# A change to a kernel

A Trainium2 kernel in raw Bass. Each change is traced through the code before it is run; then its result is given, and at the end why.

## The inputs

From the reference program:

~~~python
kernel_name = 'mk_decoder_preln_d1_seqx_r2_f2cef7'
~~~

The reference program's inputs, by name, type and shape:

~~~text
x: float32 [8, 224, 512]
ctx_1024: float32 [8, 750, 512]
mask_1x1xSxS2_fk0: float32 [1, 1, 224, 750]
L0_attn_qkv_w: float32 [1536, 512]
L0_attn_proj_w: float32 [512, 512]
L0_attn_proj_b: float32 [512]
L0_attn_curvature: float32 [1, 4, 1, 1]
L0_xattn_Wq: float32 [512, 512]
L0_xattn_bq: float32 [512]
L0_xattn_Wk: float32 [512, 512]
L0_xattn_bk: float32 [512]
L0_xattn_Wv: float32 [512, 512]
L0_xattn_bv: float32 [512]
L0_xattn_Wo: float32 [512, 512]
L0_xattn_bo: float32 [512]
L0_ffn_w_q: float32 [512, 2048]
L0_ffn_bn_gamma: float32 [2048]
L0_ffn_bn_beta: float32 [2048]
L0_ffn_keys: float32 [8, 128, 2, 128]
L0_ffn_down_embed: float32 [16384, 512]
L0_ffn_up_embed: float32 [16384, 512]
~~~

## The kernel

This version passes the check below. Parts that the changes do not touch are left out, as marked.

~~~python
from contextlib import ExitStack
import concourse.bass as bass
from concourse import mybir
F32 = mybir.dt.float32
U32 = mybir.dt.uint32
ALU = mybir.AluOpType
ACT = mybir.ActivationFunctionType
AX_X = mybir.AxisListType.X
B, S, D = 8, 224, 512
SC = 750
H, HD = 16, 32
N_SDPA, N_HYP, N_COS = 6, 4, 6
N_DOT = N_SDPA + N_COS
HEADS = (*range(N_SDPA), *range(N_SDPA + N_HYP, H), *range(N_SDPA, N_SDPA + N_HYP))
P = 128
KC = D // P
TT = 112
NT = S // TT
CT, NC = 125, SC // 125
# ... lines 20 to 22 left out
HYW = TT + S
LN_EPS = 1e-5
NEG = -3.0e38
SQRT_HD = float(HD) ** 0.5
def spread(ap, axis, n):
    ap = ap.unsqueeze(axis)
    shape = list(ap.shape)
    shape[axis] = n
    return ap.to_broadcast(shape)
class Steps:
    def __init__(self, sem, per):
        self.sem, self.per = sem, per
    def at(self, b, n):
        return b * self.per + n
def self_units():
    return ([(t, h) for t in range(NT) for h in range(N_DOT)]
            + [(t, h) for t in range(NT) for h in range(N_DOT, H)])
UNITS = self_units()
N_SDOT = NT * N_DOT
SELF_QUADS = [UNITS[u][:1] + (UNITS[u][1] // 4,) for u in range(0, NU, 4)]
NQ = NU // 4
TURNS = [0]
for turn_tile, _ in SELF_QUADS:
    TURNS.append(TURNS[-1] + turn_tile + 1)
QKV_ORDER = (0, 1, 3, 4, 2, 5)
N_NORM = N_COS + N_HYP
AHEAD_TILES = (B - 1) * S // P // 2 * 2
EDGE = (B - 1) * S - AHEAD_TILES * P
NRING, NLAST, NSELF = 6, 8, 12
ROOT_AT, LN_AT = 0, 4
RECIP_AT = {10: 0, 12: 1, 14: 2, 18: 4, 20: 3, 22: 5}
LAST_ROUND = N_SDOT // 4
FRONT_PE = {(0, 1): [("qkv_half", 0)], (0, 3): [("qkv_rest", 0), ("qkv", 1)], (1, 1): [("qkv", 2)], (2, 0): [("qkv", 3)],
            (3, 0): [("qkv", 4)], (3, 2): [("keys", 0)], (4, 0): [("qkv", 5)], (4, 2): [("keys", 1)], (5, 0): [("keys", 2)],
            (5, 1): [("turn_qk", 0)], (5, 2): [("turn_qk", 1)], (5, 3): [("turn_qk", 2)], (6, 0): [("keys", 3)],
            (6, 1): [("turn_qk", 3)], (6, 2): [("turn_qk", 4)], (6, 3): [("turn_qk", 5)], (7, 0): [("keys", 4)],
            (7, 3): [("keys", 5)]}
FRONT_DVE = {(1, 0): [("rotate", 0)], (1, 3): [("rotate", 1)], (1, 4): [("add_squares", 0), ("rotate", 2)],
             (2, 3): [("add_squares", 1), ("rotate", 3)], (2, 4): [("add_squares", 2)],
             (3, 3): [("add_squares", 3), ("close_sums", 0)], (4, 3): [("factors", 0)],
             (4, 4): [("scale_qk", 0), ("scale_qk", 1)], (5, 3): [("scale_qk", 2), ("scale_qk", 3)],
             (5, 4): [("keys_turned", 0)], (6, 4): [("keys_turned", 1)]}
FRONT_ACT = {(3, 0): ("values", 0), (3, 2): ("keys_out", 0), (4, 0): ("values", 1), (4, 2): ("keys_out", 1),
             (5, 0): ("keys_out", 2), (5, 1): ("turned", 0), (5, 3): ("turned", 2), (6, 0): ("keys_out", 3),
# ... lines 67 to 72 stand in the diff
            return ctx.enter_context(nc.sbuf_tensor(name, shape, dt))
        def sem(name):
            return ctx.enter_context(nc.semaphore(name))
        def steps(name, per):
            return Steps(sem(name), per)
        acc_flat = acc[:].rearrange("p n d -> p (n d)")
        xn_flat = xn_all[:].rearrange("p n d -> p (n d)")
        xt_flat = xn_t[:].rearrange("p c n -> p (c n)")
        w_qkv = acc_flat[:, 0:3 * KC * D].rearrange("p (c n) -> p c n", c=KC)
        x_in = acc_flat[0:TT, 3 * KC * D:3 * KC * D + NT * D].rearrange("p (t d) -> p t d", t=NT)
        w_proj, w_q, w_k = (xn_flat[:, i * KC * D:(i + 1) * KC * D].rearrange("p (c n) -> p c n", c=KC) for i in range(3))
        v_s = xn_flat[0:TT, 3 * KC * D:3 * KC * D + NT * D].rearrange("p (t d) -> p t d", t=NT)
        ctx_t = xt_flat[:, 0:KC * SC].rearrange("p (c n) -> p c n", c=KC)
        qk = xt_flat[0:TT, KC * SC:KC * SC + 2 * NT * (D + P)].rearrange("p (r n) -> p r n", r=2 * NT)
        rot_at = KC * SC + 2 * NT * (D + P)
        rot = xt_flat[0:TT, rot_at:rot_at + 3 * D].rearrange("p (i d) -> p i d", i=3)
        keys_t = w_in[:].rearrange("p (c n) -> p c n", c=KC + 1)
        w_v = sb("w_v", [P, KC, D])
        w_o = sb("w_o", [P, KC, D])
        proj_b = sb("proj_b", [P, D])
        bv = sb("bv", [P, D])
        bo = sb("bo", [P, D])
        bq = sb("bq", [P, KC])
        bk = sb("bk", [P, KC])
        rot_cos = sb("rot_cos", [TT, NT, HD])
        rot_sin = sb("rot_sin", [TT, NT, HD])
        curv = sb("curv", [P, N_HYP])
        mask = sb("mask", [TT, NT, SC])
        mask_bias = sb("mask_bias", [TT, NT, SC])
        ident = sb("ident", [P, P])
        causal = sb("causal", [TT, S])
        minus_half = sb("minus_half", [TT, NT])
        half = sb("half", [TT, 2 * NT * N_NORM])
        neg_curv = sb("neg_curv", [P, N_HYP])
        inv_curv = sb("inv_curv", [P, N_HYP])
        root_inv_curv = sb("root_inv_curv", [P, N_HYP])
        ones = sb("ones", [TT, 1])
        norm_add = sb("norm_add", [TT, N_NORM])
        factor = sb("factor", [TT, 2 * NT, H])
        k_t = sb("k_t", [P, KC, SC])
        v_c = sb("v_c", [CT, NC, D])
        x_b = sb("x_b", [TT, NT, D])
        x_n = sb("x_n", [TT, NT, D])
        act_t = sb("act_t", [P, KC, S])
# ... lines 117 to 127 left out
        x2_n = flat[:, 0:NT * D].rearrange("p (t d) -> p t d", t=NT)
# ... lines 129 to 132 left out
        squares = rot[:, 0:2, N_SDPA * HD:D]
# ... lines 134 to 141 left out
        x1 = sb("x1", [TT, NT, D])
# ... lines 143 to 204 left out
        v_done = steps("v_done", NC)
        v_ready = steps("v_ready", NC)
# ... lines 207 to 246 left out
        last = B - 1
# ... lines 248 to 270 left out
        def _(sp):
            def weight(dst, src, loaded):
                sp.dma_start(dst[:], src.rearrange("(c p) n -> p c n", p=P)).then_inc(loaded, 16)
            def next_inputs(b):
# ... lines 275 to 277 left out
                sp.wait_ge(v_done.sem, v_done.at(b, NC))
# ... lines 279 to 286 left out
            def experts_in():
# ... lines 288 to 300 left out
                for half in range(2):
                    first_w = a["ffn_wq"].rearrange("(c p) (f n) -> f p c n", p=P, n=P)[bass.ds(half * HF, 1)]
                    sp.dma_start(w_in[:, half * KC * P:(half + 1) * KC * P].rearrange("p (c n) -> p c n", c=KC),
                                 first_w.rearrange("o p c n -> (o p) c n")).then_inc(first_w_in, 16)
                for half in range(2):
                    first_k = a["keys_t"].rearrange("p (f n) -> f p n", n=NK)[bass.ds(half * HF, 1)]
# ... lines 307 to 316 left out
            for part in range(3):
                cols = slice(part * D, (part + 1) * D)
# ... lines 319 to 338 left out
        def _(pe):
# ... lines 340 to 346 left out
            def qkv(b, n, part=None):
# ... lines 348 to 359 left out
                for kc in {None: range(KC), 0: range(KC // 2), 1: range(KC // 2, KC)}[part]:
                    mm = nc.tensor.matmul(rows_bank(b, n)[0:TT, :], act_t[:, kc, t * TT:(t + 1) * TT],
                                          w_qkv[:, kc, third * D:(third + 1) * D],
# ... lines 363 to 389 left out
            def turn_qk(b, g):
# ... lines 391 to 401 left out
                for c in range(KC if r < 2 else 2):
                    src = qk[:, 2 * t + r, c * P:(c + 1) * P] if r < 2 else qk[:, 2 * t + c, D:D + P]
                    mm = nc.tensor.transpose(qk_bank(b, g)[:, c * TT:(c + 1) * TT], src, ident[0:TT, 0:TT])
                mm.then_inc(qk_tr.sem, 1)
            def front(b, q, place):
                if b is None:
                    return
                for stage, part in FRONT_PE.get((q, place), ()):
# ... lines 410 to 419 left out
            def hyp_scores(b, t):
# ... lines 421 to 423 left out
                for c in (KC - 1, KC):
                    for hh in range(N_HYP):
                        rows = head_rows_of(hh)
                        mm = nc.tensor.matmul(bank[hh][0:TT, 0:nk], q_s[rows, c, t * TT:(t + 1) * TT],
                                              keys_t[rows, c, 0:nk], start=(c == KC - 1), stop=(c == KC))
# ... lines 429 to 441 left out
            def values_group(b, j, prev, parts=range(KC)):
                if parts[0] == 0:
                    if j == 0:
                        pe.wait_ge(k_ready.sem, k_ready.at(b, 7))
                    elif j == 1 and prev is not None:
                        pe.wait_ge(x2_ready.sem, x2_ready.at(prev, NT))
                    else:
                        pe.wait_ge(v_ready.sem, v_ready.at(b, j))
                for kc in parts:
                    mm = nc.tensor.matmul(ps_y[0:CT, :], ctx_t[:, kc, j * CT:(j + 1) * CT], w_v[:, kc, :],
                                          start=(kc == 0), stop=(kc == KC - 1))
                if parts[-1] == KC - 1:
                    mm.then_inc(v_done.sem, 1)
# ... lines 455 to 463 left out
            def self_scores(b, s):
# ... lines 465 to 470 left out
                for i in range(4):
                    rows = head_rows_of(i)
                    mm = nc.tensor.matmul(bank[i][0:TT, 0:nk], q_s[rows, c, t * TT:(t + 1) * TT],
                                          keys_t[rows, c, 0:nk], start=True, stop=True)
# ... lines 475 to 492 left out
                else:
                    pe.wait_ge(k_ready.sem, k_ready.at(b, 2 * KC))
                for j in range(t + 1):
                    for i in range(4):
                        h = 4 * c + i
                        mm = nc.tensor.matmul(out_rows(i), v_s[:, j, h * HD:(h + 1) * HD],
                                              prob_s[:, s % 2, j, i, :], start=(j == 0), stop=(j == t))
                mm.then_inc(pv_done.sem, 1)
            def cross_scores(b, q, part):
                t, c = q % NT, q // NT
                if part == 1 or q >= 1:
                    pe.wait_ge(cs_masked.sem, cs_masked.at(b, 4 * q + 2 * part))
                for i in range(4):
                    rows = head_rows_of(i)
                    mm = nc.tensor.matmul(bank[i][0:TT, 0:HC], q_t[rows, c, t * TT:(t + 1) * TT],
                                          k_t[rows, c, part * HC:(part + 1) * HC], start=True, stop=True)
                mm.then_inc(cs_done.sem, 1)
            def cross_turn(b, u):
                pe.wait_ge(cp_ready.sem, cp_ready.at(b, u + 1))
                for i in range(2):
                    n = 2 * u + i
                    out = turn_bank[turn_place(n)]
                    if turn_place(n) == 2 and n % 8 == 2:
                        pe.wait_ge(co_ready.sem, co_ready.at(b, u // 4))
                    elif u >= 1:
                        pe.wait_ge(cpt_ready.sem, cpt_ready.at(b, turn_before(n) + 1))
                    for j in range(3):
                        o = (3 * i + j) * CT
                        mm = nc.tensor.transpose(out[0:CT, j * TT:(j + 1) * TT], cross_rows(b, u, 1)[:, 0, o:o + CT],
                                                 ident[0:TT, 0:TT])
                    mm.then_inc(cp_tr.sem, 1)
            def cross_weigh(b, q):
                if q >= 1:
                    pe.wait_ge(co_ready.sem, co_ready.at(b, q))
                else:
                    pe.wait_ge(so_ready.sem, so_ready.at(b, NQ))
                for j in range(NC):
                    if j % 3 == 0:
                        pe.wait_ge(cpt_ready.sem, cpt_ready.at(b, 8 * q + 6 + j // 3 + 1))
                    for i in range(4):
                        h = q // NT * 4 + i
                        mm = nc.tensor.matmul(out_rows(i), v_c[:, j, h * HD:(h + 1) * HD],
                                              prob_t[0:CT, i, j * TT:(j + 1) * TT], start=(j == 0),
                                              stop=(j == NC - 1))
# ... lines 537 to 544 stand in the diff
                    values_group(b, s - 2, prev)
                elif s == NC + 1:
                    keys_group(b, 7)
            def middle(b, prev):
                pe.wait_ge(q_turned.sem, q_turned.at(b, 2 * NT))
                pe.wait_ge(k_turned.sem, k_turned.at(b, NT))
                if prev is not None:
                    pe.wait_ge(k_ready.sem, k_ready.at(b, 6))
                    pe.wait_ge(cs_masked.sem, cs_masked.at(prev, NU))
                hyp_scores(b, 0)
                if prev is not None:
                    cross_weigh(prev, NQ - 2)
                else:
                    keys_group(b, START_KEYS + 1)
                hyp_scores(b, 1)
                if prev is not None:
                    for u in (NU - 4, NU - 3):
                        cross_turn(prev, u)
                else:
                    keys_group(b, START_KEYS + 2)
                self_scores(b, 0)
                keys_group(b, 6 if prev is not None else 7)
                if prev is not None:
                    for u in (NU - 2, NU - 1):
                        cross_turn(prev, u)
                    cross_weigh(prev, NQ - 1)
                self_scores(b, 1)
                values_group(b, 0, prev)
                if prev is not None:
                    spread_sums(prev, 1)
                for s in range(1, NQ + 2):
                    if 2 <= s < N_SDOT // 4:
                        self_scores(b, s)
                    fill(b, s, prev)
                    if 1 <= s <= NQ:
                        if s == 1 and prev is not None:
                            pe.wait_ge(act_ready.sem, act_ready.at(prev, 3 * NT))
                        self_turn(b, s - 1)
                    if s == NQ + 1:
                        spread_sums(b, 0)
                    if s >= 2:
                        self_weigh(b, s - 2, prev)
                for t in range(NT):
                    if t == 1:
# ... lines 589 to 592 left out
                values_group(b, NC - 1, prev, range(KC - 1))
# ... lines 594 to 599 left out
                values_group(b, NC - 1, prev, range(KC - 1, KC))
# ... lines 601 to 606 left out
            def turn_edge():
                pe.wait_ge(xn_edge_in, 16)
                pe.wait_ge(v_ready.sem, v_ready.at(last, NC))
# ... lines 610 to 695 left out
            def first_front():
                for n, j in enumerate(QKV_ORDER):
# ... lines 698 to 726 left out
        def _(dve):
# ... lines 728 to 773 left out
            def factors(b):
                dve.wait_ge(norms_ready.sem, norms_ready.at(b, 1))
                nc.vector.tensor_scalar(sums[:, :, 0:N_COS], norms[:, :, 0:N_COS], 1e-12, None, ALU.max)
                times = qk[:, :, D:].rearrange("p r (h d) -> p r h d", d=HD)
# ... lines 778 to 785 left out
            def scale_qk(b, r):
                view = qk[:, r, 0:D].rearrange("p (h d) -> p h d", h=H)
# ... lines 788 to 794 left out
            def front(b, q, place):
                if b is None:
                    return
                for stage, part in FRONT_DVE.get((q, place), ()):
# ... lines 799 to 813 left out
            def values_out(b, j):
                dve.wait_ge(v_done.sem, v_done.at(b, j + 1))
                nc.vector.tensor_tensor(v_c[:, j, :], ps_y[0:CT, :], bv[0:CT, :], ALU.add)\
                    .then_inc(v_ready.sem, 1)
# ... lines 818 to 832 left out
                                            spread_out(b, k, t)[:, 0:KC * TT].rearrange("p (c n) -> p c n", c=KC),
                                            ALU.mult)\
                        .then_inc(act_ready.sem, 1)
            def residual_2(b, t):
                if t == 0:
                    dve.wait_ge(x1b_ready.sem, x1b_ready.at(b, 1))
                dve.wait_ge(proj_done.sem, proj_done.at(b, NT + t + 1))
                nc.vector.tensor_tensor(x2[:, t, :], cross_bank(b, t)[0:TT, :], x_b[:, t, :], ALU.add)\
                    .then_inc(x2_ready.sem, 1)
            def output_stats(b, tiles=range(NT)):
                for t in tiles:
                    nc.vector.bn_stats(stats[:, t, :], x2[:, t, :])
                nc.vector.drain()
                for t in tiles:
                    nc.vector.bn_aggr(mean_var[:, t, :], stats[:, t, :])
                nc.vector.drain()
                cols = slice(tiles[0], tiles[-1] + 1)
                nc.vector.tensor_scalar(var_eps[:, cols], mean_var[:, cols, 1], LN_EPS, None, ALU.add)\
                    .then_inc(x2_var_ready.sem, 1)
            def output_normed(b, tiles=range(NT)):
                dve.wait_ge(x2_rstd_ready.sem, x2_rstd_ready.at(b, 1 + tiles[0]))
                for t in tiles:
                    nc.vector.tensor_scalar(x2_n[:, t, :], x2[:, t, :], mean_var[:, t, 0:1], rstd[:, t:t + 1],
                                            ALU.subtract, ALU.mult).then_inc(x2n_ready.sem, 1)
            def hyp_arg(b, g):
                t, hh = g // N_HYP, g % N_HYP
                nk = (t + 1) * TT
                dve.wait_ge(hyp_done.sem, hyp_done.at(b, t + 1))
                nc.vector.tensor_scalar(hyp_part(arg, t, hh), by_tile(bank[hh][0:TT, 0:nk]),
                                        neg_curv[0:TT, hh:hh + 1], 1.0 + 1e-7, ALU.mult, ALU.max)\
                    .then_inc(arg_ready.sem, 1)
            def shift(b, u):
                t, h = UNITS[u]
                nk = (t + 1) * TT
                if u < N_SDOT:
                    dve.wait_ge(s_done.sem, s_done.at(b, u // 4 + 1))
                    src = by_tile(bank[u % 4][0:TT, 0:nk])
                else:
                    src = hyp_part(hyp, t, h - N_DOT)
                if u >= NSELF:
                    dve.wait_ge(p_tr.sem, p_tr.at(b, TURNS[(u - NSELF) // 4 + 1]))
                dve.sem_inc(passed_dve, 1)
                nc.vector.tensor_tensor_reduce(by_tile(rows_s[:, u % NSELF, 0:nk]), src,
                                               by_tile(causal_of(t)), -1.0, 3.4e38,
# ... lines 877 to 884 stand in the diff
                    values_out(b, s - 2)
                if s == 3 and prev is not None:
                    output_stats(prev)
                if s == NC and prev is not None:
                    output_normed(prev)
            def middle(b, prev):
                if prev is not None:
                    shifted(prev, NU - 4)
                for g in range(N_HYP):
                    hyp_arg(b, g)
                if prev is not None:
                    shifted(prev, NU - 3)
                for g in range(N_HYP, N_HYP * NT):
                    hyp_arg(b, g)
                if prev is not None:
                    for u in (NU - 2, NU - 1):
                        shifted(prev, u)
                for u in range(4):
                    shift(b, u)
                dve.wait_ge(arg1_ready.sem, arg1_ready.at(b, 1))
                nc.vector.scalar_tensor_tensor(hyp, arg, -1.0, hyp, ALU.add, ALU.mult)\
                    .then_inc(hyp_sq_ready.sem, 1)
                if prev is not None:
                    inverses(prev, 1)
                for u in range(4, 8):
                    shift(b, u)
                values_out(b, 0)
                if prev is not None:
                    outputs(prev, 1)
                for s in range(1, NQ + 1):
                    for u in range(max(4 * s, 8), 4 * s + 4) if s < LAST_ROUND else range(4 * s, NU) if s == LAST_ROUND else ():
                        if u in RECIP_AT:
                            i = RECIP_AT[u]
                            if i == 0:
                                dve.wait_ge(hyp_scaled.sem, hyp_scaled.at(b, 1))
                            part = hyp[:, i // 2, (i % 2) * 2 * TT:(i % 2 + 1) * 2 * TT]
                            nc.vector.reciprocal(part, part)
                            nc.vector.drain()
                        shift(b, u)
                    fill(b, s, prev)
                inverses(b, 0)
                outputs(b, 0)
            def tail(b):
# ... lines 928 to 940 left out
                values_out(b, NC - 1)
# ... lines 942 to 1237 left out
        def _(pool):
# ... lines 1239 to 1261 left out
            def front(b):
                root(b, 0, slice(0, NT))
                for r in range(2 * NT):
                    pool.wait_ge(rot_parts.sem, rot_parts.at(b, r + 1))
                    nc.gpsimd.tensor_tensor(qk[:, r, 0:D], rot_a[:, r % 2, :], rot_b, ALU.add)\
                        .then_inc(rot_ready.sem, 1)
                    pool.wait_ge(rot_ready.sem, rot_ready.at(b, r + 1))
                    heads = qk[:, r, N_SDPA * HD:D]
# ... lines 1270 to 1304 left out
HF = 8
KD = 128
NK = 128
TOP = 8
NF = 2 * HF
TOK = B * S
NTF = TOK // P
# ... lines 1312 to 1315 left out
RING = 6
HU = TOP // 2
SPT = TOP // HU
NV = NTF * SPT
ND = TOP // HU
# ... lines 1321 to 1323 left out
PIECE_AT = {n0: i for i, (n0, n1) in enumerate(PIECES)}
def build_experts(nc, a, out, x2_dram, x2n_dram, acc, xn_all, xn_t, w_in, keys, gamma, beta, stats, ps_q, ps_m, ps_out, ident):
    with ExitStack() as ctx:
# ... lines 1327 to 1330 left out
        rows = sb("rows", [P, RING, HU, 2 * D])
# ... lines 1332 to 1338 left out
        q_t = sb("q_t", [P, TOK])
        best = sb("best", [P, 2, NTF, TOP])
        best_at = sb("best_at", [P, 2, NTF, TOP], U32)
        best_at_f = sb("best_at_f", [P, 2, NTF, TOP])
        top = sb("top", [P, NTF, TOP])
        at = sb("at", [P, NTF, TOP], U32)
        at_xy = sb("at_xy", [P, 2, PICK], U32)
        at_f = sb("at_f", [P, 2, PICK])
        chosen = sb("chosen", [P, 2, PICK])
        eight = sb("eight", [P, TOP])
        soft = sb("soft", [P, NTF, TOP])
        soft_sum = sb("soft_sum", [P, NTF])
        idx_next = sb("idx_next", [P, PICK], U32)
        gate_next = sb("gate_next", [P, PICK])
        idx = sb("idx", [P, PICK], U32)
        gate = sb("gate", [P, PICK])
        hidden = sb("hidden", [P, 2, HU])
        active = sb("active", [P, 2, HU])
        weight = sb("weight", [P, 2, HU])
        diag = sb("diag", [P, TOP, P])
        x2_in = sem("x2_in")
        ident_made = sem("ident_made")
        iota_ready = sem("iota_ready")
        w_loaded = [sem(f"w_loaded{s}") for s in range(2)]
        q_done = sem("q_done")
        bn_var = sem("bn_var")
        bn_std = sem("bn_std")
        affine_ready = sem("affine_ready")
        q_ready = sem("q_ready")
        sims_made = sem("sims_made")
        searched = sem("searched")
        soft_in = sem("soft_in")
        soft_out = sem("soft_out")
        idx_ready = sem("idx_ready")
        idx_here = sem("idx_here")
        rows_in = [sem(f"rows_in{g}") for g in range(RING)]
        rows_used = sem("rows_used")
        hidden_ready = sem("hidden_ready")
        active_ready = sem("active_ready")
        weight_ready = sem("weight_ready")
        diag_ready = sem("diag_ready")
        acc_done = sem("acc_done")
        out_stored = sem("out_stored")
        passed_dve = sem("passed_dve")
# ... lines 1383 to 1390 stand in the diff
            return ps_q[c]
        def sims_out(head, half, g):
            if head == 0 and half == 0:
                return ps_q[g // 2][:, (g % 2) * TPB * NK:(g % 2 + 1) * TPB * NK]
            return ps_m[g % 2][:, 0:TPB * NK]
        def sims_needed(head, half, g):
            if head == 0 and half == 0:
                return min(g // 2 * 2 + 2, NG)
            return NG * nth(head, half) + g + 1
        FIRST_SEARCHES = [(half, g) for n0, n1 in PIECES for half in range(2) for g in range(n0 // TPB, n1 // TPB)]
        def first_searched(half, g):
            return FIRST_SEARCHES.index((half, g)) + 1
        def piece_of(n0, n1):
            n = n1 - n0
            pair = q_t[:, 0:n * TOP * TOP].rearrange("p (t x y) -> p t x y", x=TOP, y=TOP)
            match = q_t[:, 0:2 * n * TOP * TOP].rearrange("p (s t k j) -> p s t k j", s=2, k=TOP, j=TOP)
            return pair, match
        def group(g):
            return range(g * TPB, min(NTF, (g + 1) * TPB))
        assert NTF % TPB == 0
        PE_STEPS = {k: [] for k in range(40)}
        DVE_STEPS = {k: [] for k in range(40)}
        for half, (p0, m0) in enumerate(((0, 12), (12, 23))):
            for i in range(2 * QC):
                PE_STEPS[p0 + i].append(("project", half, i))
            for c in range(QC):
                DVE_STEPS[p0 + 2 * c + 3].append(("count", half, c))
            DVE_STEPS[p0 + 10].append(("affine", half, 0))
            for g in range(NG):
                PE_STEPS[m0 + g].append(("match", half, g))
                DVE_STEPS[m0 + g + 2].append(("search", half, g))
        for k, part in ((32, 0), (33, 1), (34, 2), (35, 3)):
            DVE_STEPS[k].append(("pairs", 0, part))
        for k, part in ((36, 0), (36, 1), (37, 2), (38, 3), (39, 4)):
            DVE_STEPS[k].append(("choice", 0, part))
# ... lines 1426 to 1432 stand in the diff
                    2: [("search", 1, 3), ("search", 1, 4)], 3: [("search", 1, 5), ("search", 1, 6)],
                    4: [("pairs", 0, 0), ("pairs", 0, 1)], 5: [("pairs", 0, 2), ("pairs", 0, 3)],
                    6: [("choice", 0, 0), ("choice", 0, 1)], 7: [("choice", 0, 2), ("choice", 0, 3), ("choice", 0, 4)]}
        REST_ACT = {5: [("soften", 0, 0)]}
# ... lines 1437 to 1455 stand in the diff
            for h in range(HF):
                for v in range(NV):
                    def step():
                        for head, k in steps_in(h, v):
                            steps(head, k)
                    unit(h, v // SPT, v % SPT, step)
            finish()
        block = ctx.enter_context(nc.Block())
        @block.sync
        def _(sp):
            w_v = a["ffn_wq"].rearrange("(c p) (f n) -> f p c n", p=P, n=KD)
            k_v = a["keys_t"].rearrange("p (f n) -> f p n", n=NK)
            def block_in(head, half):
                f = head + half * HF
                src = w_v[bass.ds(f, 1)].rearrange("o p c n -> (o p) c n")
                sp.dma_start(w_q[:, half], src).then_inc(w_loaded[half], 16)
                src = k_v[bass.ds(f, 1)].rearrange("o p n -> (o p) n")
                sp.dma_start(keys[:, half], src).then_inc(w_loaded[half], 16)
            for dst, src in ((xn_all, x2n_dram), (acc, x2_dram)):
                sp.dma_start(dst[:, AHEAD_TILES:NTF, :], src.rearrange("(n p) d -> p n d", p=P)[:, AHEAD_TILES:NTF, :])\
                    .then_inc(x2_in, 16)
            for h in range(HF - 1):
                for half in range(2):
                    sp.wait_ge(sims_made, NG * nth(h, half) + NG)
                    block_in(h + 1, half)
            for t in range(NTF):
                sp.wait_ge(acc_done, NTF * (HF - 1) + t + 1 + 2)
                sp.dma_start(out.rearrange("b s d -> (b s) d")[t * P:(t + 1) * P, :], acc[:, t, :])\
                    .then_inc(out_stored, 16)
            sp.wait_ge(out_stored, 16 * NTF)
        @block.gpsimd
        def _(pool):
            nc.gpsimd.memset(ident[:], 0.0).then_inc(ident_made, 1)
            pool.wait_ge(ident_made, 1)
            nc.gpsimd.affine_select(out=ident[:], in_=ident[:], compare_op=ALU.not_equal, fill=1.0, base=0,
                                    pattern=[[-1, P]], channel_multiplier=1).then_inc(ident_made, 1)
            nc.gpsimd.iota(eight[:], [[1, TOP]], channel_multiplier=0, allow_small_or_imprecise_dtypes=True)\
                .then_inc(iota_ready, 1)
            table = a["experts"]
            for h in range(HF):
                for v in range(NV):
                    if h == 0 and v % SPT == 0 and v // SPT in PIECE_AT:
                        pool.wait_ge(idx_ready, PIECE_AT[v // SPT] + 1)
                        pool.sem_inc(passed_pool, 1)
                    if h >= 1 and v == 0:
                        pool.wait_ge(idx_ready, h + len(PIECES))
                        pool.sem_inc(passed_pool, 1)
                    if h >= 1 and v % (NV // 2) == 0:
# ... lines 1504 to 1518 stand in the diff
                n, c, part = nth(head, half), i // 2, i % 2
                if i == 0 and head >= 1:
                    pe.wait_ge(w_loaded[half], 32 * head)
                if part == 0:
                    if n == 2:
                        pe.wait_ge(searched, first_searched(0, min(2 * c + 1, NG - 1)))
                    elif n >= 3:
                        pe.wait_ge(q_ready, QC * (n - 1) + c + 1)
                for kc in (2 * part, 2 * part + 1):
                    mm = nc.tensor.matmul(q_bank(head, half, c)[:, 0:QN], w_q[:, half, kc, :], xn_t[:, kc, c * QN:(c + 1) * QN],
                                          start=(kc == 0), stop=(kc == KC - 1))
                if part == 1:
                    mm.then_inc(q_done, 1)
            def match_keys(head, half, g):
                n = nth(head, half)
                last_c = min(QC, -(-P * TPB * (g + 1) // QN))
                pe.wait_ge(q_ready, QC * n + (QC if n == 0 else max(2, last_c) if n == 1 else last_c))
                if n == 1 and g >= 2:
                    pe.wait_ge(searched, first_searched(1, g - 2))
                elif n >= 2:
                    pe.wait_ge(searched, NG * n + g - 1)
                for i in group(g):
                    mm = nc.tensor.matmul(sims_out(head, half, g)[:, (i % TPB) * NK:(i % TPB + 1) * NK],
                                          q_t[:, i * P:(i + 1) * P], keys[:, half, :], start=True, stop=True)
                mm.then_inc(sims_made, 1)
            def steps(head, k):
                for stage, half, part in steps_of(PE_STEPS, REST_PE, head, k):
# ... lines 1546 to 1557 stand in the diff
            def first_head():
                for i in range(2, 2 * QC):
                    project(0, 1, i)
                for g in range(NG):
                    match_keys(0, 0, g)
                for g in range(REST[0] // TPB):
                    match_keys(0, 1, g)
            pe.sem_inc(rows_used, 2 * RING)
            pe.sem_inc(q_done, QC + 1)
            first_head()
            run_heads(steps, unit, lambda: None)
        @block.vector
        def _(dve):
            def count(head, half, c):
                dve.wait_ge(q_done, QC * nth(head, half) + c + 1)
                nc.vector.bn_stats(stats[:, c, :], q_bank(head, half, c)[:, 0:QN])
                if c == QC - 1:
                    nc.vector.drain()
                    nc.vector.bn_aggr(mean_var[:], stats[:].rearrange("p c n -> p (c n)"))
                    nc.vector.drain()
                    nc.vector.tensor_scalar(var_eps[:], mean_var[:, 1:2], BN_EPS, None, ALU.add).then_inc(bn_var, 1)
            def affine(head, half):
                f = head + half * HF
                dve.wait_ge(bn_std, nth(head, half) + 1)
                nc.vector.reciprocal(rstd[:], std[:])
                nc.vector.drain()
                nc.vector.tensor_tensor(scale[:], rstd[:], gamma[:, bass.ds(f, 1)], ALU.mult)
                nc.vector.drain()
                nc.vector.tensor_tensor(shift[:], mean_var[:, 0:1], scale[:], ALU.mult)
                nc.vector.drain()
                nc.vector.tensor_tensor(shift[:], beta[:, bass.ds(f, 1)], shift[:], ALU.subtract)\
                    .then_inc(affine_ready, 1)
            def search(head, half, g):
                dve.wait_ge(sims_made, sims_needed(head, half, g))
                dve.sem_inc(passed_dve, 1)
                def sims(i):
                    return sims_out(head, half, g)[:, (i % TPB) * NK:(i % TPB + 1) * NK]
                for i in group(g):
                    nc.vector.max(best[:, half, i, :], sims(i))
                nc.vector.drain()
                for i in group(g):
                    last = nc.vector.max_index(best_at[:, half, i, :], best[:, half, i, :], sims(i))
                last.then_inc(searched, 1)
            def pairs(head, part, n0=0, n1=NTF):
# ... lines 1602 to 1628 left out
                    for s in range(2):
                        nc.vector.tensor_tensor(match[:, s].rearrange("p t k j -> p (t k) j"),
                                                spread(at_f[:, s, picks], 2, TOP),
                                                spread(eight[:], 1, (n1 - n0) * TOP), ALU.is_equal)
                elif part == 2:
                    for s in range(2):
                        nc.vector.tensor_tensor(match[:, s], match[:, s], spread(best_at_f[:, s, n0:n1], 2, TOP),
                                                ALU.mult)
                elif part == 3:
                    for s in range(2):
                        nc.vector.tensor_reduce(chosen[:, s, picks], match[:, s].rearrange("p t k j -> p (t k) j"),
                                                AX_X, ALU.add)
                else:
                    picked, gates = (idx, gate) if head == 0 else (idx_next, gate_next)
                    nc.vector.scalar_tensor_tensor(picked[:, picks], chosen[:, 0, picks], float(NK),
                                                   chosen[:, 1, picks], ALU.mult, ALU.add).then_inc(idx_ready, 1)
                    dve.wait_ge(soft_out, PIECE_AT[n0] + 1 if head == 0 else head + len(PIECES))
                    nc.vector.tensor_reduce(soft_sum[:, n0:n1], soft[:, n0:n1], AX_X, ALU.add)
                    nc.vector.drain()
                    nc.vector.reciprocal(soft_sum[:, n0:n1], soft_sum[:, n0:n1])
                    nc.vector.drain()
                    nc.vector.tensor_tensor(gates[:, picks].rearrange("p (t k) -> p t k", k=TOP), soft[:, n0:n1],
                                            spread(soft_sum[:, n0:n1], 2, TOP), ALU.mult)
            def steps(head, k):
                n0, n1 = REST if head == 0 else (0, NTF)
                for stage, half, part in steps_of(DVE_STEPS, REST_DVE, head, k):
                    if stage == "count":
                        count(head, half, part)
                    elif stage == "affine":
                        affine(head, half)
                    elif stage == "search":
                        search(head, half, part)
                    elif stage == "pairs":
                        pairs(head, part, n0, n1)
                    else:
                        choice(head, part, n0, n1)
            def add_rows(h, t):
                if h < 0:
                    return
                dve.wait_ge(rows_used, 2 * (NV * h + SPT * (t + 1) + RING))
                nc.vector.tensor_tensor(acc[:, t, :], acc[:, t, :], ps_out[t % 2][:], ALU.add).then_inc(acc_done, 1)
            def unit(h, t, s, step):
                v = SPT * t + s
# ... lines 1672 to 1680 stand in the diff
                if v == 0 and h >= 1:
                    nc.vector.drain()
                    nc.vector.tensor_copy(gate[:], gate_next[:])
                    nc.vector.drain()
                if s == 0:
                    add_rows(*two_before(h, t))
                step()
                dve.wait_ge(active_ready, NV * h + v + 1)
                nc.vector.tensor_tensor(weight[:, b, :], active[:, b, :], gate[:, HU * v:HU * (v + 1)], ALU.mult)\
                    .then_inc(weight_ready, 1)
            def add_last():
                for t in (NTF - 2, NTF - 1):
                    add_rows(HF - 1, t)
            def first_head():
                count(0, 0, QC - 1)
                affine(0, 0)
                for c in range(QC):
                    count(0, 1, c)
                affine(0, 1)
                dve.wait_ge(iota_ready, 1)
                for n0, n1 in PIECES[:-1]:
                    for half in range(2):
                        for g in range(n0 // TPB, n1 // TPB):
                            search(0, half, g)
                    for part in range(4):
                        pairs(0, part, n0, n1)
                    for part in range(5):
                        choice(0, part, n0, n1)
                nc.vector.drain()
            dve.sem_inc(acc_done, 2)
            first_head()
            run_heads(steps, unit, add_last)
        @block.scalar
        def _(act):
            def root(head, half):
                act.wait_ge(bn_var, nth(head, half) + 1)
                nc.scalar.activation(std[:], var_eps[:], ACT.Sqrt).then_inc(bn_std, 1)
            def affine(head, half):
                n = nth(head, half)
                act.wait_ge(affine_ready, n + 1)
                for c in range(QC):
                    if n >= 1:
                        act.wait_ge(sims_made, NG * (n - 1) + min(NG, -(-QN * (c + 1) // (P * TPB))))
# ... lines 1724 to 1736 left out
            def unit(h, t, s, step):
                v = SPT * t + s
                b = v % 2
                act.wait_ge(hidden_ready, NV * h + v + 1)
                nc.scalar.activation(active[:, b, :], hidden[:, b, :], ACT.Gelu_apprx_tanh).then_inc(active_ready, 1)
                act.wait_ge(weight_ready, NV * h + v + 1)
                act.wait_ge(rows_used, 2 * (NV * h + v - ND + 1 + RING))
                for k in range(HU):
                    nc.scalar.activation(diag[:, HU * (v % ND) + k, :], ident[:], ACT.Copy, scale=weight[:, b, k:k + 1])\
# ... lines 1746 to 1755 left out
def build(nc, a, out):
    x2_dram = nc.dram_tensor("x2_dram", [TOK, D], F32, kind="Internal").ap()
    x2n_dram = nc.dram_tensor("x2n_dram", [TOK, D], F32, kind="Internal").ap()
    with ExitStack() as ctx:
        def sb(name, shape):
            return ctx.enter_context(nc.sbuf_tensor(name, shape, F32))
        acc = sb("acc", [P, NTF, D])
        xn_all = sb("xn_all", [P, NTF, D])
# ... lines 1764 to 1780 left out
def kernel(**inputs):
# ... lines 1782 to 1785 left out
    rows = np.concatenate([np.arange(h * HD, (h + 1) * HD) for h in HEADS])
    qkv = inputs["L0_attn_qkv_w"].reshape(3, D, D)[:, rows, :].reshape(3 * D, D)
# ... lines 1788 to 1791 left out
    arrays = {
# ... lines 1793 to 1796 left out
        "w_proj_t": inputs["L0_attn_proj_w"][:, rows].T,
# ... lines 1798 to 1813 left out
    out = nc.dram_tensor("out_0", (B, S, D), mb.dt.float32, kind="ExternalOutput").ap()
    build(nc, aps, out)
    return run(nc, [{"in_" + k: v for k, v in arrays.items()}], core_ids=[0]).results[0]["out_0"]
~~~

## The check

Each version is built for the chip and then run in the instruction-level simulator with its race detector on. The run must end, and the outputs must be finite and agree with the reference within bounds. A version can fail by a data race, a semaphore race, a deadlock, NaN or inf, wrong values, a read of memory that it has not written, or a refusal by the build. The simulator fills memory that was never written with NaN and refuses most reads of bytes that still belong to an earlier tile.

## Change 1, to the kernel above

~~~diff
--- before.py
+++ after.py
@@ -67,6 +67,7 @@
              (6, 1): ("turned", 3), (6, 3): ("turned", 5), (7, 0): ("keys_out", 4), (7, 3): ("keys_out", 5)}
 FRONT_FIRST = ((5, 0), (6, 0))
 START_KEYS = 4
+START_VALUES = {1: 1, 3: 2, 5: 3, 7: 4}
 def build_attention(nc, a, x2_dram, x2n_dram, acc, xn_all, xn_t, w_in, keys, gamma, beta, q_stats, ps_s, ps_t, ps_o, ps_y):
     with ExitStack() as ctx:
         def sb(name, shape, dt=F32):
@@ -537,8 +538,8 @@
                 mm.then_inc(cpv_done.sem, 1)
             def fill(b, s, prev):
                 if prev is None:
-                    if s < NC - 1:
-                        values_group(b, s, prev)
+                    if s in START_VALUES:
+                        values_group(b, START_VALUES[s], prev)
                 elif s in (1, 2):
                     cross_out(prev, s - 1)
                 elif 3 <= s < NC + 1:
@@ -877,8 +878,8 @@
                                                ALU.add, ALU.min, neg_max[:, u:u + 1]).then_inc(s_shifted.sem, 1)
             def fill(b, s, prev):
                 if prev is None:
-                    if s < NC - 1:
-                        values_out(b, s)
+                    if s in START_VALUES:
+                        values_out(b, START_VALUES[s])
                 elif s in (1, 2):
                     residual_2(prev, s - 1)
                 elif 3 <= s < NC + 1:
@@ -1383,8 +1384,8 @@
         passed_pool = sem("passed_pool")
         def nth(head, half):
             return 2 * head + half
-        def uses(slot):
-            return (NV - 1 - slot) // RING + 1
+        def turn(h, v):
+            return divmod(NV * h + v, RING)
         def q_bank(head, half, c):
             if head == 0 and half == 1:
                 return (ps_m[0], ps_m[1], ps_out[0], ps_out[1])[c]
@@ -1426,7 +1427,8 @@
         ACT_STEPS = {9: [("root", 0, 0)], 10: [("affine", 0, 0)], 21: [("root", 1, 0)], 22: [("affine", 1, 0)],
                      35: [("soften", 0, 0)]}
         N_STEPS = 40
-        LAST_AT = 20
+        LEAD = 20
+        AHEAD = 0
         REST = PIECES[-1]
         REST_PE = {0: [("match", 1, 3), ("match", 1, 4)], 3: [("match", 1, 5), ("match", 1, 6)]}
         REST_DVE = {0: [("search", 0, 3), ("search", 0, 4)], 1: [("search", 0, 5), ("search", 0, 6)],
@@ -1437,19 +1439,22 @@
         FIRST_REST = ((0,), (1,), (2,), (3,), (4, 5), (6, 7))
         def steps_of(table, rest, head, k):
             return (rest if head == 0 else table).get(k, ())
-        START_AT = 1
-        def unit_of(head, k):
-            if head == 1:
-                return START_AT + k // 2
-            return NV * (head - 1) - (NV - LAST_AT) + 1 + k * NV // N_STEPS
-        DEAL = {}
-        for v, found in enumerate(FIRST_REST):
-            DEAL[v] = [(0, k) for k in found]
-        for head in range(1, HF):
-            for k in range(N_STEPS):
-                DEAL.setdefault(unit_of(head, k), []).append((head, k))
+        FIRST_TURNS = [min(N_STEPS, max(0, 2 * (v - 2))) for v in range(NV + 1)]
+        SECOND_TURNS = [0, 1, 2, 3, 4, 5, 6, 7, 8, 10, 12, 13, 14, 15, 16, 17, 18, 20]
+        SECOND_AT = NV - len(SECOND_TURNS) + 1
         def steps_in(h, v):
-            return DEAL.get(NV * h + v, ())
+            if h == 0:
+                found = [(0, k) for k in (FIRST_REST[v] if v < len(FIRST_REST) else ())]
+                found += [(1, k) for k in range(FIRST_TURNS[v], FIRST_TURNS[v + 1])]
+                if v >= SECOND_AT:
+                    found += [(2, k) for k in range(SECOND_TURNS[v - SECOND_AT], SECOND_TURNS[v - SECOND_AT + 1])]
+                return found
+            found = []
+            if h + 1 < HF and v + LEAD < N_STEPS:
+                found.append((h + 1, v + LEAD))
+            if h + 2 < HF and v >= NV - LEAD:
+                found.append((h + 2, v - NV + LEAD))
+            return found
         def two_before(h, t):
             return (h, t - 2) if t >= 2 else (h - 1, NTF - 2 + t)
         def run_heads(steps, unit, finish):
@@ -1504,15 +1509,15 @@
                         part = slice(v // (NV // 2) * PICK // 2, (v // (NV // 2) + 1) * PICK // 2)
                         nc.gpsimd.tensor_copy(idx[:, part], idx_next[:, part]).then_inc(idx_here, 1)
                         pool.wait_ge(idx_here, 2 * (h - 1) + v // (NV // 2) + 1)
-                    last = v - RING if v >= RING else v + (NV - 1 - v) // RING * RING - NV
+                    slot = turn(h, v)[1]
                     for k in range(HU):
                         if k % 2 == 0:
-                            pool.wait_ge(rows_used, 2 * (NV * h + last + RING) + k // 2 + 1)
+                            pool.wait_ge(rows_used, 2 * (NV * h + v) + k // 2 + 1)
                             pool.sem_inc(passed_pool, 1)
                         e = v * HU + k
-                        pool.indirect_dma_start(rows[:, v % RING, k, :], None, table[:, :],
+                        pool.indirect_dma_start(rows[:, slot, k, :], None, table[:, :],
                                                 bass.IndirectOffsetOnAxis(ap=idx[:, e:e + 1], axis=0))\
-                            .then_inc(rows_in[v % RING], 16)
+                            .then_inc(rows_in[slot], 16)
         @block.tensor
         def _(pe):
             def project(head, half, i):
@@ -1546,12 +1551,13 @@
                     (project if stage == "project" else match_keys)(head, half, part)
             def unit(h, t, s, step):
                 v = SPT * t + s
+                slot = turn(h, v)[1]
                 step()
                 if s == 0:
                     pe.wait_ge(acc_done, NTF * h + t + 1)
                 for k in range(HU):
                     pe.wait_ge(diag_ready, HU * (NV * h + v) + k + 1)
-                    mm = nc.tensor.matmul(ps_out[t % 2][:], diag[:, HU * (v % ND) + k, :], rows[:, v % RING, k, D:],
+                    mm = nc.tensor.matmul(ps_out[t % 2][:], diag[:, HU * (v % ND) + k, :], rows[:, slot, k, D:],
                                           start=(s == 0 and k == 0), stop=(s == SPT - 1 and k == HU - 1))
                     if k % 2 == 1:
                         mm.then_inc(rows_used, 1)
@@ -1672,9 +1678,10 @@
                 b = v % 2
                 if h == 0 and v == SPT * AHEAD_TILES:
                     dve.wait_ge(x2_in, 32)
-                dve.wait_ge(rows_in[v % RING], 16 * HU * (uses(v % RING) * h + v // RING + 1))
+                turns, slot = turn(h, v)
+                dve.wait_ge(rows_in[slot], 16 * HU * (turns + 1))
                 for k in range(HU):
-                    down = rows[:, v % RING, k, 0:D]
+                    down = rows[:, slot, k, 0:D]
                     last = nc.vector.tensor_tensor_reduce(down, down, xn_all[:, t, :], 1.0, 0.0, ALU.mult, ALU.add,
                                                           hidden[:, b, k:k + 1])
                 last.then_inc(hidden_ready, 1)
~~~

### Trace

1. Hunks in order.
 - `START_VALUES = {1: 1, 3: 2, 5: 3, 7: 4}` is added.
 - PE `fill` and DVE `fill` for `prev is None` use it: `ps_y`, `v_c`, `v_done`, `v_ready`.
 - `uses` is replaced by `turn(h, v) = divmod(NV*h+v, RING)`.
 - `LAST_AT` becomes `LEAD = 20` and `AHEAD = 0`.
 - `DEAL` is replaced by `FIRST_TURNS`, `SECOND_TURNS` and a new `steps_in`. This re-times every project, match, count, affine, search, pairs and choice step (`q_t`, `ps_q`, `q_ready`, `q_done`, `sims_made`).
 - Pool, PE and DVE index `rows` and `rows_in` by the global slot, with new thresholds.

2. Constants. TOK = 1792, NTF = 14, HU = 4, SPT = 2, NV = 28, ND = 2, RING = 6. The step tables give QC = 4 (project has eight i values, QN = 448) and NG = 7. NU = 32 and NQ = 8.

3. Start values. PE fills at s = 1..9 and DVE at s = 1..8, so all of j = 1..4 run on both. PE j=2 at s=3 needs `v_ready` 2, from DVE s=1. PE j=4 at s=7 needs 4, from `values_out(3)` at DVE s=5. DVE s=7 waits for `v_done` 5, from the PE fill at s=7, ahead of `self_turn(b, 6)`. DVE shifts at s=6 reach u=31 and need `TURNS[5]`, from `self_turn(b, 4)` at PE s=5. No cycle shows. Later `values_group(b, NC-1)` wants 5, which exists by then. Other users of `ps_y` in this stretch stand in lines left out.

4. Ring. `rows_used` starts at 12 and gains 2 per unit. For unit N, Pool waits for 2N+1 and then 2N+2. Unit N-6 gives 12+2(N-6)+1 = 2N+1 after k=1 and 2N+2 after k=3. N=5 needs 12, met by the preload; N=28 needs 57 and 58, from unit 22, which used the same slot 4. The DVE reads of the down half come before `hidden_ready`, active, weight, diag and the matmul, so the reuse is ordered.

5. `rows_in[slot]` gains 4·16 = 64 per turn and DVE waits for 64·(turns+1). N=28 gives turns 4, slot 4: earlier users 4, 10, 16, 22, so 5·64 is right. The next turn's increments need PE past the matmul of this turn, hence past this wait. The ring closes.

6. `idx` and `idx_next`. In steady state, choice part 4 of head h+1 is k=39 at v=19. DVE has already waited for `rows_in` of unit 19, and Pool issues that after the v=14 copy with its `idx_here` wait. This is ordered.

7. New deal, head 0. `FIRST_TURNS[v]` = 2(v-2), so unit v carries head 1 steps 2(v-2) and 2(v-2)+1: v=11 has 18, 19; v=12 has 20, 21; v=13 has 22, 23; v=20 has 36, 37; v=21 has 38, 39. `SECOND_TURNS` has 18 entries, so `SECOND_AT` = 11. Head 2: v=11 has k=0, v=12 has 1, v=18 has 7, v=19 has 8 and 9, v=20 has 10 and 11, v=27 has 18 and 19. Head 1 then picks up at k = v+20, so none is lost. The old deal ran heads serially; now they overlap.

8. Can PE project head 2 at unit 11? Step (2, 0) is `project(2, 0, 0)`, n = 4. For n >= 3 it executes `pe.wait_ge(q_ready, QC * (n - 1) + c + 1)` = 13. `match_keys` wants `QC * n + QC` = 4 at n=0, 4n+max(2, last_c) at n=1 and 4n+last_c later, so `q_ready` counts four per (head, half) from zero. Value 13 is therefore the first column block of n=3, head 1 half 1, from the ACT affine in `22: [("affine", 1, 0)]`. Step 22 of head 1 is dealt to unit 13.

9. Must PE pass unit 11 before ACT reaches that step? PE `unit` runs `step()` before its matmuls, so while it waits, unit 11 has added nothing to `rows_used`. After units 0..10 the value is 12+22 = 34. The w_loaded wait is no obstacle: steps 18, 19 run first, so all head 1 half 0 matches are issued.

10. ACT, unit 12: `act.wait_ge(rows_used, 2 * (NV * h + v - ND + 1 + RING))` = 2·(12-2+1+6) = 34, met. Its steps include root k=21. DVE unit 12 does search 6 and count 3, whose `q_done` comes from k=19 on PE at unit 11, ahead of the blocked step.

11. ACT, unit 13: the same wait is 2·(13-2+1+6) = 36. That needs PE's unit 11 matmuls. The printed body of ACT `unit` has no `step()` before this wait; the call must be in the lines after the diag loop starts. So affine k=22 is issued only after `rows_used` reaches 36.

12. Could DVE or Pool lift `rows_used`? Only PE increments it. DVE reaches unit 13, does its own affine (after `bn_std`) and gives `affine_ready`, but `q_ready` 13 needs ACT. The cycle is: PE unit 11 waits for `q_ready` >= 13, ACT unit 13 waits for `rows_used` >= 36, and each releases the other. No timing avoids it.

13. Under the old deal head 2 k=0 fell at unit 28-7 = 21, and head 1 k=22 at 1+11 = 12, so the wait was met long before. In the new steady state k=0 is at v=8 and k=22 of the previous head at v=2, also fine. The trouble is only in head 0.

14. A second place: `q_t` is scratch for `match` in choice. In steady state v=18 runs (h+1, 38) before (h+2, 10) on DVE, whose drains precede `affine_ready`, so the last scratch read is done. In head 0, DVE affine (2, 10) is at v=20, while head 1's part 3, reading `match`, is k=38 at v=21. ACT could write `q_t` under that read (the write itself is in lines left out). It lies nine units past the stall, so it is not reached.

15. Weighing. The `q_ready`/`rows_used` cycle in units 11 and 13 of head 0 is certain on every schedule and comes before the possible `q_t` race. One unseen point is the exact place of ACT's `step()`, which the printed lines put after the wait. The forecast is a deadlock.

Verdict before the run: it deadlocks (chance of passing: 8 in 100).

### Result

The version deadlocked.

~~~text
DeadlockException: Deadlock detected!
simulate(): machine quiescent with 42 timeline(s) still parked — deadlock:
  core 0 I-15103: parked on SemWait { wait: SyncWait { sync_type: semaphore, id: 200, ant_name: Some("e_sims_made"), wait_mode: sem_ge_imm, wait_value: Some(28), wait_reg: None }, receive_overhead_ns: 0 }
  core 0 I-15451: parked on SemWait { wait: SyncWait { sync_type: semaphore, id: 212, ant_name: Some("e_rows_used"), wait_mode: sem_ge_imm, wait_value: Some(35), wait_reg: None }, receive_overhead_ns: 8 }
  core 0 I-19033: parked on SemWait { wait: SyncWait { sync_type: semaphore, id: 199, ant_name: Some("e_q_ready"), wait_mode: sem_ge_imm, wait_value: Some(13), wait_reg: None }, receive_overhead_ns: 29 }
  core 0 I-21912: parked on SemWait { wait: SyncWait { sync_type: semaphore, id: 212, ant_name: Some("e_rows_used"), wait_mode: sem_ge_imm, wait_value: Some(36), wait_reg: None }, receive_overhead_ns: 7 }
[cut]
~~~

## Trying a fix

Steps 8 to 12 found it: e_q_ready 13 is PE's wait at unit 11, e_rows_used 36 ACT's at unit 13. The cut message's 35 and 28 are Pool and SP behind them. `FIRST_TURNS` must start one unit earlier, which also cures step 14's `q_t` overlap.

~~~diff
--- before.py
+++ after.py
@@ -1440,5 +1440,5 @@
         def steps_of(table, rest, head, k):
             return (rest if head == 0 else table).get(k, ())
-        FIRST_TURNS = [min(N_STEPS, max(0, 2 * (v - 2))) for v in range(NV + 1)]
+        FIRST_TURNS = [min(N_STEPS, max(0, 2 * (v - 1))) for v in range(NV + 1)]
         SECOND_TURNS = [0, 1, 2, 3, 4, 5, 6, 7, 8, 10, 12, 13, 14, 15, 16, 17, 18, 20]
         SECOND_AT = NV - len(SECOND_TURNS) + 1
~~~

Head 1 regains its old places: step 22 falls to unit 12, where ACT needs `rows_used` 34, exactly what PE units 0 to 10 leave. DVE unit 12 needs nothing from blocked PE unit 11. Step 38 falls to unit 20, ahead of head 2's affine on DVE, so the `q_t` scratch is free. Head 2 keeps its places. The remaining risk is a hidden race in later heads or in left-out lines; it looks small. Chance of passing: 86 in 100.

The patched version passed the check.

The pass confirms that starting head 1 one unit earlier cures the wait cycle; it was not run on a chip. The patch gives up the later start of head 1. "`FIRST_TURNS` must start one unit earlier" is too strong: a later `SECOND_TURNS` would break the cycle too. "e_rows_used 36 ACT's" is not certain, since DVE's `add_rows(0, 5)` in unit 14 also waits for 36. No run tested the `q_t` overlap or the other hunks alone.

## Why change 1 failed

The code decides the rule: a step that waits for another engine must not precede work that engine needs before it can supply the count. Before the change, `unit_of` dealt the affine nine units ahead of the step that waits for it. The Trainium skill's hang page ("Debugging Trainium Hangs") lists an unsatisfiable set of semaphore waits as a cause, so a chip would hang too.

The trace in hindsight. Steps 8 to 12 decided it, and their counts hold. Step 11 inferred from printed lines that ACT's `step()` follows its `rows_used` wait, though the call itself is left out; the deadlock fits that placement. Step 1 says too much with "every": head 0's own steps come from the unchanged `FIRST_REST` and keep their units. Step 3 left other users of `ps_y` open; the patched version passes with those start values unchanged. Step 14's possible `q_t` race was never reached. The patched version does not have it in that form: head 1's steps 38 and 39 and head 2's step 10 all fall at unit 20, and `steps_in` lists head 1's first, so DVE's last read of `match` precedes head 2's affine.

To carry over. When a software pipeline is re-dealt so that two heads overlap, compute for each early wait which unit of which engine supplies the count, and check that everything the supplier waits for up to that point needs nothing from the waiting step or later.
